# A change to a kernel

A Trainium2 kernel in raw Bass. Each change is traced through the code before it is run; then its result is given, and at the end why.

## The inputs

The reference program's inputs, by name, type and shape:

~~~text
x: float32 [8, 512, 512]
itok_B_0_15: int32 [8]
itok_B_34_63: int32 [8]
fside_Bx16xSxS_0: float32 [8, 16, 512, 512]
itok_B_0_7: int32 [8]
condB_dt: float32 [8]
mask_Bx1xSxS_bk0: bool [8, 1, 512, 512]
L0_cond_down_W: float32 [128, 512]
L0_cond_down_b: float32 [128]
L0_cond_up_W: float32 [512, 128]
L0_cond_up_b: float32 [512]
L0_cond_expert_W: float32 [16, 128, 128]
L0_cond_expert_b: float32 [16, 128]
L0_cond_domain_emb: float32 [16, 128]
L0_cond_ln_gamma: float32 [512]
L0_cond_ln_beta: float32 [512]
L1_cond_W_ada: float32 [512, 1024]
L1_cond_b_ada: float32 [1024]
L1_cond_Wq: float32 [512, 512]
L1_cond_bq: float32 [512]
L1_cond_Wk: float32 [512, 512]
L1_cond_bk: float32 [512]
L1_cond_Wv: float32 [512, 512]
L1_cond_bv: float32 [512]
L1_cond_Wo: float32 [512, 512]
L1_cond_bo: float32 [512]
L1_cond_W1: float32 [512, 2048]
L1_cond_b1: float32 [2048]
L1_cond_W2: float32 [2048, 512]
L1_cond_b2: float32 [512]
L1_cond_g2: float32 [512]
L1_cond_beta2: float32 [512]
L2_cond_Wi: float32 [8, 512, 2048]
L2_cond_bi: float32 [8, 2048]
L2_cond_Wo: float32 [8, 2048, 512]
L2_cond_bo: float32 [8, 512]
L2_cond_gamma: float32 [8, 512]
L2_cond_beta: float32 [8, 512]
L3_cond_A_grid: float32 [2, 512, 512]
L3_cond_B_grid: float32 [3, 512, 512]
~~~

## The kernel

This version passes the check below. Parts that the changes do not touch are left out, as marked.

~~~python
import math
from contextlib import ExitStack
import numpy as np
import concourse.bass as bass
from concourse import mybir
ALU = mybir.AluOpType
ACT = mybir.ActivationFunctionType
F32 = mybir.dt.float32
F16 = mybir.dt.float16
BF16 = mybir.dt.bfloat16
I32 = mybir.dt.int32
U8 = mybir.dt.uint8
LINKS_A = 18
LINKS_B = 134
P = 128
B, S, D = 8, 512, 512
T = S // P
C = D // P
NE0, A = 16, 128
H, HD = 16, 32
G = H // 4
FF = 2048
NF = FF // P
# ... lines 24 to 35 left out
        for key, bank in order:
# ... lines 37 to 55 left out
NR = 3
def pv_parts(u):
    return [(v, kb) for v in range(NQ // 2) for kb in range(T) if 2 * v + 3 + kb // 2 == u]
BESIDE = {0: [("v", 2), ("xT", 0), ("xT", 1)], 1: [("v", 3), ("xT", 2), ("xT", 3)],
          2: [("down",), ("q", 1)], 3: [("expert",), ("k", 1)], 4: [("up", 0), ("up", 1)],
          5: [("R", 0), ("up", 2), ("up", 3)], 6: [("q", 2)], 7: [("k", 2)], 9: [("R", 1)], 10: [("q", 3)],
          11: [("k", 3)], 13: [("R", 2)], 17: [("R", 3)]}
ACT_AFTER = {0: 3, 1: 3, 2: 3, 3: 2, 5: 0, 6: 3, 9: 0, 10: 3, 13: 0, 17: 0}
DVE_AFTER = {4: 2, 5: 2}
ACT_L0 = {8: (("scale0", 0), ("scale0", 1)), 9: (("scale0", 2), ("scale0", 3)),
          13: (("scale1", 0),), 14: (("scale1", 1),), 16: (("scale1", 2), ("scale1", 3))}
DVE_L0 = {5: (("stats0", 0), ("stats0", 1)), 6: (("stats0", 2), ("stats0", 3)),
          10: (("stats1", 0), ("stats1", 1)), 11: (("stats1", 2), ("stats1", 3))}
POOL_L0 = {2: (("up_bias",),), 9: (("rstd", 0),), 10: (("gain0", 0), ("gain0", 1)), 11: (("gain0", 2), ("gain0", 3)),
           14: (("rstd", 1),)}
OF_THIS = ("q", "k", "v", "R")
def attention_slots(final):
    order, ring = [], 0
    for u in range(SLOTS_ALL):
        if u < NQ:
            order += [(("S", u, i), i) for i in range(4)]
        for v, kb in pv_parts(u):
            if v % 2 == 0 and kb == 0:
                order.append((("ctx", v // 2), 7))
        keys = [("T", u - 2, 3)] if 1 < u <= NQ + 1 else []
        keys += [key for key in BESIDE.get(u, []) if not final or key[0] in OF_THIS] + ([("T", u - 1, i) for i in range(3)] if 0 < u <= NQ else [])
        for key in keys:
            order.append((key, 4 + ring % 3))
# ... lines 84 to 89 stand in the diff
    w2 = [(a["W2"][k * P:(k + 2) * P, :].rearrange("(k p) n -> p k n", p=P), k) for k in range(0, NF, 2)]
    return w1[:C] + w2[:2] + w1[C:C + 2] + w2[2:3] + w1[C + 2:] + w2[3:]
def staged(stage, late, i, at):
    v = stage[:, i, :] if i < C else late[:, i - C, :] if i < NS else stage[:, i - NS + 2, :]
    return v if isinstance(at, tuple) else v.rearrange("p (k n) -> p k n", k=2)
def staged_in(stage_in, i):
    if i < NS:
        return stage_in[i], 16
    return stage_in[(2, 3, NS, 0)[i - NS]], 32
def vectors(a, cols):
    return [(cols["g2"][:, :], a["g2"].partition_broadcast(P)), (cols["beta2"][:, :], a["beta2"].partition_broadcast(P)),
            (cols["b1"][:, :], a["b1"]), (cols["dt"][:, :], a["dt"].partition_broadcast(P)),
            (cols["b2"][:, :], a["b2"].partition_broadcast(P)), (cols["idx"][:, :], a["idx2"].rearrange("(o b) -> o b", o=1))]
def attention_order(final):
    order = [(("q", 0), 4), (("k", 0), 5), (("v", 0), 6), (("v", 1), 7)]
    order += attention_slots(final)
    order += [(("x1T", c), 4 + c) for c in range(C)]
    return order + [(("wo", t), t) for t in range(T)]
def is_final(it):
    return isinstance(it, int)
def attention_pass(nc, a, ada_rows, x2_dram, sh):
    stage, late, stage_in, cols, cols_in = sh["stage"], sh["late"], sh["stage_in"], sh["cols"], sh["cols_in"]
    x1T, x1T_split, w_hi, w_split, x2_out = sh["hT"], sh["hT_split"], sh["w_hi"], sh["w_split"], sh["x2_out"]
    banks = Banks(attention_order(False), ("ctx",))
    banks_final = Banks(attention_order(True), ("ctx",), attention_order(False))
    with ExitStack() as ctx:
        def sb(name, shape, dt):
            return ctx.enter_context(nc.sbuf_tensor(name, shape, dt))
        def sem(name):
            return ctx.enter_context(nc.semaphore(name))
# ... lines 120 to 140 left out
        xT = [sb(f"xT_{h}", [P, C, S], F16) for h in ("hi", "lo")]
        q32 = sh["w1_words"][:, 12:16, :]
        k32 = sb("k32", [P, C, S], F32)
        v32 = sb("v32", [P, T, D], F32)
        mask_raw = sb("mask_raw", [P, T, S], U8)
        mask_add = sb("mask_add", [P, T, S], BF16)
        NB = 6
        USES = [len(range(n, 2 * H, NB)) for n in range(NB)]
        bias = stage[:, :, :].rearrange("p n (h s) -> p n h s", h=2)
        tiles = sh["w1_words"][:, 0:4 * NR, :]
        nmax = sb("nmax", [P, 2, 4], F32)
        rsum = sb("rsum", [P, T, H], F32)
        rinv = sb("rinv", [P, T, 4], F32)
        rinv_x = sb("rinv_x", [P, T, P], F32)
        rinv_T = sb("rinv_T", [P, S], F32)
        ctx32 = sb("ctx32", [P, S], F32)
        pT = late[:, :, :].rearrange("p (v i) (t q) -> p v i t q", v=2, t=T)
        hid32 = rinv_T
        hT = [ctx32[:, h * D // 2:(h + 1) * D // 2].bitcast(F16) for h in range(2)]
        RAWS = [tiles[:, 8, :], tiles[:, 9, :]]
        RAWS += [tiles[:, 4 * i:4 * i + 4, :].rearrange("p t s -> p (t s)") for i in range(2)]
        RAWS += [pT[:, 0, 2 * i:2 * i + 2, :, :].rearrange("p i t q -> p (i t q)") for i in range(2)]
        x2t = tiles[:, 1:2 * T:2, :]
        steps_i = sb("steps_i", [P, B], I32)
        steps = sb("steps", [P, B], F32)
        freq = sb("freq", [P, 2], F32)
        ang = sb("ang", [P, C, B], F32)
        turns = sb("turns", [P, C, B], F32)
        emb = sb("emb", [P, C, B], F32)
        w_ada = bias[:, 0:4, :, :].rearrange("p n t s -> p n (t s)")
        b_ada = x1[0:1, 0:2, :].rearrange("p t d -> p (t d)")
        ones_row = sb("ones_row", [1, B], F32)
        rows = x1[0:B, 2:4, :].rearrange("p t d -> p (t d)")
        stats = sb("stats", [P, T, 6], F32)
        mv = sb("mv", [P, T, 2], F32)
        var = sb("var", [P, T], F32)
        rstd = sb("rstd", [P, T], F32)
        shift = sb("shift", [P, T], F32)
        newt = sb("newt", [P, T], F32)
        psum = [ctx.enter_context(nc.psum_tensor(f"bank{i}", [P, S], F32)) for i in range(8)]
        full = [sem(f"bank{i}_full") for i in range(8)]
        raw_in = [sem(f"raw{i}_in") for i in range(6)]
        vec_in = sem("vec_in")
        vec_later_in = sem("vec_later_in")
        dom_in = sem("dom_in")
        dom_clipped = sem("dom_clipped")
        ident_set = sem("ident_set")
        weights_split = sem("weights_split")
        x_in = sem("x_in")
        mask_in = sem("mask_in")
        expert_in = sem("expert_in")
        ada_in = sem("ada_in")
        bias_in = [sem(f"bias{i}_in") for i in range(NB)]
        mask_ready = sem("mask_ready")
        expert_ready = sem("expert_ready")
        x_hi = sem("x_hi")
        x1_hi = sem("x1_hi")
        stats_ready = sem("stats_ready")
        first_full = sem("first_tiles_full")
        weights_hi = sem("weights_hi")
        hid_ready = sem("hid_ready")
        steps_in = sem("steps_in")
        w_ada_in = sem("w_ada_in")
        angles_reduced = sem("angles_reduced")
        emb_ready = sem("emb_ready")
        ada_full = sem("ada_full")
        rows_ready = sem("ada_rows_ready")
        rows_out = sem("ada_rows_out")
        pool_chain = sem("pool_chain")
        pool_carrier = sem("pool_wait_carrier")
        xT_split = sem("xT_split")
# ... lines 212 to 238 left out
        block = ctx.enter_context(nc.Block())
        BEGUN = {"vector": (pT_ready[0], ctx_ready, scored, ctx_split),
                 "scalar": (x2_out, prob_ready, pT_ready[1], v32_ready), "tensor": (pv_done,)}
        base = {s: 1 for sems in BEGUN.values() for s in sems}
        base |= {xT_split: C, hid_ready: 2, y_ready: T, x1T_split: C, x2_ready: T}
        def begin(eng, name):
            for s in BEGUN[name]:
                eng.sem_inc(s, 1)
        def read_by(key):
            name, k = key[0], key[-1] if len(key) > 1 else 0
            return {"xT": (xT_split, C, k), "down": (hid_ready, 2, 0), "expert": (hid_ready, 2, 1),
                    "up": (y_ready, T, k), "x1T": (x1T_split, C, k), "q": (q32_ready, C, k),
                    "k": (k32_ready, C, k), "v": (v32_ready, T, k), "S": (scored, H * T, k),
                    "T": (pT_ready[k // 2], H * T // 2, k % 2), "R": (rinv_T_ready, G, k),
                    "ctx": (ctx_ready, G, k), "wo": (x2_ready, T, k)}[name]
        def place(it, key):
            return (banks_final if is_final(it) else banks).place[key]
        def claim(pe, it, key):
            bank, _, last = place(it, key)
            signal, per, k = read_by(last)
            if last[0] == "S":
# ... lines 260 to 262 left out
            first = (banks_final if is_final(it) else banks).first[key]
            pe.wait_ge(signal, base.get(signal, 0) + it * per + (0 if first else k + 1))
            return psum[bank]
        def arrived(eng, it, key):
            bank, before, _ = place(it, key)
            eng.wait_ge(full[bank], it * banks.uses[bank] + before + 1)
            return psum[bank]
        def full_of(it, key):
            return full[place(it, key)[0]]
        def beside(it, u):
            return [key for key in BESIDE.get(u, []) if not is_final(it) or key[0] in OF_THIS]
        FIRST = [("xT", c) for c in range(C)] + [("down",), ("expert",)] + [("up", t) for t in range(T)]
        FIRST += [("x1T", c) for c in range(C)]
        FIRST_BANK = {key: i if i < 6 else i - 6 for i, key in enumerate(FIRST)}
        def before_it(it):
            return 0 if it is None else it + 1
        def l0_tile(eng, it, key):
            if it is None:
                eng.wait_ge(first_full, FIRST.index(key) + 1)
                return psum[FIRST_BANK[key]]
# ... lines 283 to 293 left out
        def _(sp):
# ... lines 295 to 334 left out
            for dst, src in vectors(a, cols):
                sp.dma_start(dst, src).then_inc(cols_in, 16)
            def sequence(it):
# ... lines 338 to 344 left out
                if is_final(it):
                    sp.wait_ge(x2_out, 1 + 64)
                else:
                    nxt = (it + 1) % B
                    sp.wait_ge(x1_hi, it * C + C)
                    sp.sem_inc(sp_carrier, 1)
                    load_expert(bass.ds(nxt, 1))
                for t in range(T):
                    sp.wait_ge(x1b_ready, it * T + t + 1)
                    sp.sem_inc(sp_carrier, 1)
                    if is_final(it):
# ... lines 356 to 358 left out
                if not is_final(it):
# ... lines 360 to 370 left out
            for i in range(C):
                sp.dma_start(staged(stage, late, i, pieces[i][1]), pieces[i][0]).then_inc(stage_in[i], 16)
            sp.wait_ge(x2_out, 1 + 64)
            sp.dma_start(stage[:, C:C + 2, :].rearrange("p n (h s) -> p (n h) s", h=2),
                         x2_dram[0].rearrange("(t p) d -> p t d", p=P)).then_inc(stage_in[NS], 16)
            sp.wait_ge(pv_done, 1 + B * (NQ // 2))
            for i in range(C, NS):
                sp.dma_start(staged(stage, late, i, pieces[i][1]), pieces[i][0]).then_inc(stage_in[i], 16)
        @block.gpsimd
        def _(pool):
# ... lines 381 to 393 left out
            def rstd_of_norm(base, q, which):
                def link(ins):
                    pool_link(base, ins)
                    pool.sem_inc(pool_carrier, 1)
                pool.wait_ge(stats_ready, q * (2 * T) + (which + 1) * T)
                pool.sem_inc(pool_carrier, 1)
# ... lines 400 to 410 left out
            def gain(it, base, which, t):
                q = before_it(it)
                times, plus = ((ln_g[:, :], ln_b[:, :]), (ada[:, 0, :], ada[:, 1, :]))[which]
                if is_final(it):
                    times, plus = cols["g2"][:, :], cols["beta2"][:, :]
# ... lines 416 to 422 left out
            def sequence(it):
# ... lines 424 to 431 left out
                for u in range(NQ):
                    n = 2 * u
                    pool.wait_ge(bias_in[n % NB], (it * USES[n % NB] + n // NB + 1) * 16)
                    pool.tensor_tensor(bias[:, n % NB, :, :], bias[:, n % NB, :, :],
                                       mask_add[:, u % T, :].unsqueeze(1).to_broadcast([P, 2, S]), ALU.add).then_inc(masked, 1)
                    for part in POOL_L0.get(u, ()):
                        if part[0] == "up_bias" and not is_final(it):
                            up_bias(it)
                        if part[0] == "rstd" and not (is_final(it) and part[1]):
# ... lines 441 to 443 left out
                if is_final(it):
# ... lines 445 to 450 left out
            pool.wait_ge(cols_in, 16 * len(cols))
            sequence(B - 1)
        @block.tensor
        def _(pe):
            begin(pe, "tensor")
            pe.wait_ge(ident_set, 3)
            def three(out, w, x, first, last):
                pe.matmul(out, w[0], x[0], start=first, stop=False)
                pe.matmul(out, w[0], x[1], start=False, stop=False)
                return pe.matmul(out, w[1], x[0], start=False, stop=last)
            def transposes(bank, c):
                for t in range(T):
                    mm = pe.transpose(bank[:, t * P:(t + 1) * P], xin[:, t, c * P:(c + 1) * P], ident[:, :])
                return mm
            def l0_products(it, key):
                q = before_it(it)
                name, i = key[0], key[-1]
                bank = psum[FIRST_BANK[key]] if it is None else claim(pe, it, key)
                if name == "xT":
                    pe.wait_ge(x_in, q * 64 + 64)
                    mm = transposes(bank, i)
                if name == "x1T":
                    pe.wait_ge(ln0_ready if is_final(it) else x1_ready, q * T + T)
                    mm = transposes(bank, i)
                if name == "down":
                    pe.wait_ge(xT_split, q * C + C)
                    for c in range(C):
                        mm = three(bank[:, :], [w[:, c, :] for w in wdown], [x[:, c, :] for x in xT], c == 0, c == C - 1)
                if name == "expert":
                    pe.wait_ge(expert_ready, q + 1)
                    pe.wait_ge(g_split, q + 1)
                    mm = three(bank[:, :], [w[:, :] for w in wexp], hT, True, True)
                if name == "up":
                    pe.wait_ge(e_split, q + 1)
                    mm = three(bank[:, :], [x[:, i * P:(i + 1) * P] for x in hT], [w[:, :] for w in wup], True, True)
                mm.then_inc(first_full if it is None else full_of(it, key), 1)
            def spin(bank, n):
                for _ in range(n):
                    pe.matmul(psum[bank][:, 0:P], ident_bf[:, :], ident_bf[:, :], start=True, stop=True)
            SPINS = {("xT", 0): 64, ("down",): 38, ("expert",): 50, ("up", 0): 26}
# ... lines 491 to 497 left out
            for i in range(2):
                for c in range(C):
                    pe.matmul(psum[6 + i][0:B, :], emb[:, c, :], w_ada[:, c, i * D:(i + 1) * D], start=(c == 0), stop=False)
                pe.wait_ge(ident_set, 4)
                pe.matmul(psum[6 + i][0:B, :], ones_row[:, :], b_ada[:, i * D:(i + 1) * D], start=False, stop=True)\
# ... lines 503 to 506 left out
            for t in range(T):
# ... lines 508 to 510 left out
                for c in range(C):
                    mm = pe.transpose(psum[FIRST_BANK[("x1T", c)]][:, t * P:(t + 1) * P], xin[:, t, c * P:(c + 1) * P],
                                      ident[:, :])
                    if t == T - 1:
                        mm.then_inc(first_full, 1)
            spin(0, 38)
            pe.wait_ge(weights_split, 3)
            def sequence(it):
                def project(key):
# ... lines 520 to 523 left out
                    if key == ("q", 0):
                        for c in range(C):
                            pe.wait_ge(x1_hi, it * C + c + 1)
                            for w in wq:
                                pe.matmul(bank[:, :], w[:, c, 0:P], x1T[0][:, c, :], start=c == 0 and w is wq[0], stop=False)
                        for c in range(C):
                            pe.wait_ge(x1T_split, it * C + c + 1)
                            mm = pe.matmul(bank[:, :], wq[0][:, c, 0:P], x1T[1][:, c, :], start=False, stop=c == C - 1)
                        mm.then_inc(full_of(it, key), 1)
                        return
                    for c in range(C):
                        if name == "v":
                            w, x = [p[:, c, m * P:(m + 1) * P] for p in x1T], [p[:, c, :] for p in wv]
                        else:
                            w = [p[:, c, m * P:(m + 1) * P] for p in (wq if name == "q" else wk)]
                            x = [p[:, c, :] for p in x1T]
                        mm = three(bank[:, :], w, x, c == 0, c == C - 1)
                    mm.then_inc(full_of(it, key), 1)
                def spread(g):
                    bank = claim(pe, it, ("R", g))
                    pe.wait_ge(rinv_ready, it * G + g + 1)
                    for t in range(T):
                        mm = pe.transpose(bank[:, t * P:(t + 1) * P], rinv_x[:, t, :], ident[:, :])
                    mm.then_inc(full_of(it, ("R", g)), 1)
                def scores(u):
# ... lines 549 to 554 left out
                    for i in range(4):
                        bank = claim(pe, it, ("S", u, i))
                        if i >= 2:
                            pe.matmul(bank[:, :], ident_bf[:, :], mask_add[:, j, :], start=True, stop=False)
                    for i in range(4):
                        rows = slice(HD * i, HD * i + HD)
                        pe.matmul(psum[i][:, :], q32[rows, g, j * P:(j + 1) * P], k32[rows, g, :],
                                  start=i < 2, stop=True).then_inc(full[i], 1)
                def values(v, kb):
                    g = v // 2
                    if kb == 0:
                        if v % 2 == 0:
                            claim(pe, it, ("ctx", g))
# ... lines 568 to 570 left out
                    cols = slice((v % 2) * 2 * P, (v % 2) * 2 * P + 2 * P)
                    for i in range(4):
                        h = 4 * g + i
                        mm = pe.matmul(psum[7][HD * i:HD * i + HD, cols], v32[:, kb, h * HD:(h + 1) * HD],
                                       pT[:, v % 2, i, kb, :], start=kb == 0, stop=kb == T - 1)
                    if kb == T - 1:
                        mm.then_inc(pv_done, 1)
                def turn(u, i):
                    pe.wait_ge(prob_ready, 1 + it * HT + 4 * u + i + 1)
                    bank = claim(pe, it, ("T", u, i))
                    for t in range(T):
                        mm = pe.transpose(bank[:, t * P:(t + 1) * P], tiles[:, 4 * (u % NR) + i, t * P:(t + 1) * P],
                                          ident[:, :])
                    mm.then_inc(full_of(it, ("T", u, i)), 1)
                def out_products(c):
# ... lines 586 to 588 left out
                    for t in range(T):
                        if c == 0:
                            claim(pe, it, ("wo", t))
                        mm = three(psum[t][:, :], [x[:, c, t * P:(t + 1) * P] for x in xT],
                                   [p[:, c, :] for p in wo], c == 0, c == C - 1)
                        if c == C - 1:
                            mm.then_inc(full_of(it, ("wo", t)), 1)
                for key in (("q", 0), ("k", 0), ("v", 0), ("v", 1)):
                    project(key)
                for u in range(SLOTS_ALL):
                    if u < NQ:
                        scores(u)
                    if 1 < u <= NQ + 1:
                        turn(u - 2, 3)
                    for key in beside(it, u):
                        if key[0] in ("q", "k", "v"):
                            project(key)
                        elif key[0] == "R":
                            spread(key[1])
                        else:
                            l0_products(it, key)
                    if 0 < u <= NQ:
                        turn(u - 1, 0)
                        turn(u - 1, 1)
                    if u == NQ + 1:
                        out_products(0)
                        out_products(1)
                    for v, kb in pv_parts(u):
                        values(v, kb)
                    if 0 < u <= NQ:
                        turn(u - 1, 2)
                for c in range(C):
# ... lines 621 to 626 stand in the diff
        @block.scalar
        def _(act):
            begin(act, "scalar")
            def l0_part(it, key):
                q = before_it(it)
                if key[0] == "xT":
                    bank = l0_tile(act, it, key)
                    act.activation(xT[0][:, key[1], :], bank[:, :], ACT.Copy).then_inc(x_hi, 1)
                if key[0] == "x1T":
                    bank = l0_tile(act, it, key)
                    act.activation(x1T[0][:, key[1], :], bank[:, :], ACT.Copy).then_inc(x1_hi, 1)
                if key[0] == "down":
                    bank = l0_tile(act, it, key)
                    act.activation(hid32[:, :], bank[:, :], ACT.Gelu, scale=1.0 / WS, bias=down_b[:, :])\
                        .then_inc(hid_ready, 1)
                if key[0] == "expert":
                    act.wait_ge(expert_ready, q + 1)
                    act.wait_ge(g_split, q + 1)
                    bank = l0_tile(act, it, key)
                    act.activation(hid32[:, :], bank[:, :], ACT.Identity, scale=1.0 / WS, bias=exp_bias[:, :])\
                        .then_inc(hid_ready, 1)
                if key[0] in ("scale0", "scale1"):
                    which, t = int(key[0] == "scale1"), key[1]
                    act.wait_ge(rstd_ready, q * 2 + which + 1)
                    act.activation(xin[:, t, :], xin[:, t, :], ACT.Identity, scale=rstd[:, t:t + 1],
                                   bias=shift[:, t:t + 1]).then_inc(scaled1 if which else scaled0, 1)
            def weight_hi(i):
# ... lines 654 to 672 left out
            for i, plus in ((0, 1.0), (1, 0.0)):
                act.wait_ge(ada_full, i + 1)
                act.activation(rows[:, i * D:(i + 1) * D], psum[6 + i][0:B, :], ACT.Identity, bias=plus).then_inc(rows_ready, 1)
            weight_hi(5)
            for c in range(C):
                l0_part(None, ("x1T", c))
            def sequence(it):
                def take(key):
# ... lines 681 to 688 left out
                    elif name == "R":
                        bank = arrived(act, it, key)
                        act.wait_ge(ctx_ready, 1 + it * G + m)
                        if not is_final(it):
# ... lines 693 to 707 left out
                for u in range(SLOTS_ALL):
# ... lines 709 to 722 left out
                    for part in ACT_L0.get(u, ()):
                        if part[0] == "scale0" or not is_final(it):
# ... lines 725 to 728 left out
                for c in range(2):
                    l0_part(it, ("x1T", c))
                context_hi(G - 1)
                for c in range(2, C):
                    l0_part(it, ("x1T", c))
                if is_final(it):
                    for i in range(C):
                        act.wait_ge(stage_in[i], 16)
                        act.activation(sh["w1"][0][:, i, 0:2 * D], stage[:, i, :], ACT.Copy, scale=WS).then_inc(w_hi, 1)
                for t in range(T):
                    act.wait_ge(x2_ready, T + it * T + t + 1)
                    act.dma_start(x2_dram[it, t * P:(t + 1) * P, :], x2t[:, t, :]).then_inc(x2_out, 16)
# ... lines 741 to 744 left out
        def _(dve):
# ... lines 746 to 753 left out
            dve.sem_inc(x2_ready, T)
# ... lines 755 to 783 left out
            def l0_part(link, it, part):
# ... lines 785 to 797 left out
                if name == "xT":
                    bank = psum[FIRST_BANK[part] if it is None else place(it, part)[0]]
                    dve.wait_ge(x_hi, q * C + i + 1)
                    dve.tensor_tensor(xT[1][:, i, :], bank[:, :], xT[0][:, i, :], ALU.subtract).then_inc(xT_split, 1)
                if name in ("g", "e"):
                    dve.wait_ge(hid_ready, q * 2 + (1 if name == "g" else 2))
                    link(dve.tensor_copy(hT[0], hid32[:, :]))
                    dve.tensor_tensor(hT[1], hid32[:, :], hT[0], ALU.subtract)\
                        .then_inc(g_split if name == "g" else e_split, 1)
                if name == "y":
                    bank = l0_tile(dve, it, ("up", i))
# ... lines 809 to 811 left out
                if name in ("stats0", "stats1"):
                    if is_final(it):
# ... lines 814 to 817 left out
                    dve.sem_inc(carrier, 1)
                    dve.bn_aggr(mv[:, i, :], stats[:, i, :]).then_inc(stats_ready, 1)
                if name == "x1T":
                    bank = psum[FIRST_BANK[part] if it is None else place(it, part)[0]]
                    dve.wait_ge(x1_hi, q * C + i + 1)
                    dve.tensor_tensor(x1T[1][:, i, :], bank[:, :], x1T[0][:, i, :], ALU.subtract).then_inc(x1T_split, 1)
# ... lines 824 to 834 left out
            def stats_first(ready):
# ... lines 836 to 840 left out
                dve.sem_inc(carrier, 1)
                for t in range(T):
                    dve.bn_aggr(mv[:, t, :], stats[:, t, :]).then_inc(stats_ready, 1)
            def rstd_first(which):
                dve.wait_ge(stats_ready, which * T + T)
                dve.sem_inc(carrier, 1)
                link(dve.tensor_scalar(var[:, :], mv[:, :, 1], 1e-5, None, ALU.add))
                rsqrt_steps(dve, link, var[:, :], rstd[:, :], newt[:, :], rstd[:, :].bitcast(I32), var[:, :].bitcast(I32))
                dve.sem_inc(rstd_ready, 1)
            def norm_first(which, tiles):
                times, plus = ((ln_g[:, :], ln_b[:, :]), (ada[:, 0, :], ada[:, 1, :]))[which]
                for t in tiles:
# ... lines 853 to 855 left out
                    dve.sem_inc((scaled0, scaled1)[which], 1)
# ... lines 857 to 872 left out
            for c in range(C):
                l0_part(link, None, ("x1T", c))
# ... lines 875 to 877 left out
            def sequence(it):
# ... lines 879 to 882 left out
                def take(key):
# ... lines 884 to 888 left out
                    part = {"xT": ("xT", m), "down": ("g",), "expert": ("e",), "up": ("y", m)}.get(name)
                    if part:
                        l0_part(link, it, part)
                def context(g):
# ... lines 893 to 895 left out
                    dve.tensor_tensor(ctx32[:, :], psum[7][:, :], rinv_T[:, :], ALU.mult).then_inc(ctx_ready, 1)
# ... lines 897 to 903 left out
                if not is_final(it):
                    l0_part(link, it, ("expert_weights",))
                for u in range(SLOTS_ALL):
                    if u == 0:
                        dve.wait_ge(x2_out, 1 + it * 64)
                    for i in range(5):
# ... lines 910 to 913 left out
                        if i < 4 and u < NQ:
                            half = n // 2
                            bank = arrived(dve, it, ("S", u, i))
# ... lines 917 to 920 left out
                            dve.sem_inc(carrier, 1)
# ... lines 922 to 943 left out
                    for part in DVE_L0.get(u, ()):
                        if part[0] == "stats0" or not is_final(it):
                            l0_part(link, it, part)
                for c in range(2):
                    l0_part(link, it, ("x1T", c))
                context_lo(G - 1)
                for c in range(2, C):
                    l0_part(link, it, ("x1T", c))
                if is_final(it):
                    for i in range(C):
                        dve.wait_ge(w_hi, i + 1)
                        dve.scalar_tensor_tensor(out=sh["w1"][1][:, i, 0:2 * D], in0=stage[:, i, :], scalar=WS,
                                                 in1=sh["w1"][0][:, i, 0:2 * D], op0=ALU.mult, op1=ALU.subtract).then_inc(w_split, 1)
# ... lines 957 to 974 left out
def ffn_pass(nc, a, x2_dram, out, sh):
    stage, late, stage_in, cols, cols_in = sh["stage"], sh["late"], sh["stage_in"], sh["cols"], sh["cols_in"]
    w1, xT, w_hi, w_split = sh["w1"], sh["hT"], sh["w_hi"], sh["w_split"]
# ... lines 978 to 982 left out
    for n in range(STEPS):
# ... lines 984 to 987 left out
        in_ring(("up", n))
# ... lines 989 to 993 left out
    with ExitStack() as ctx:
        def sb(name, shape, dt):
            return ctx.enter_context(nc.sbuf_tensor(name, shape, dt))
        def sem(name):
            return ctx.enter_context(nc.semaphore(name))
        w2 = [sb(f"w2_{h}", [P, NF, D], F16) for h in ("hi", "lo")]
        wl = [sb(f"wl_{h}", [P, NW, 2 * D], F16) for h in ("hi", "lo")]
        raw = stage[:, 0:2, :]
        prod = stage[:, 2:4, :].rearrange("p n (h d) -> p (n h) d", h=2)
        tmp, outt = (stage[:, i, :].rearrange("p (h d) -> p h d", h=2) for i in (4, 5))
        x2_first = stage[:, C:C + 2, :].rearrange("p n (h d) -> p (n h) d", h=2)
        ident = sb("ident2", [P, P], F32)
        dmat = sb("dmat", [P, 10, P], F16)
        bi = sb("bi", [P, NF], F32)
        g2, beta2, b2, b1, dt, idx = (cols[n] for n in ("g2", "beta2", "b2", "b1", "dt", "idx"))
        l2_rows = sb("l2_rows", [P, 3, D], F32)
        x2n, x2 = (late[:, i:i + 2, :].rearrange("p n (h d) -> p (n h) d", h=2) for i in (0, 2))
        h2 = sb("h2", [P, T, D], F32)
        f = sb("f", [P, T, D], F32)
        g32 = sb("g32", [P, 2, S], F32)
        gT = [sb(f"g2T_{h}", [P, 4, S], F16) for h in ("hi", "lo")]
        grid = sb("grid", [P, 3, D], F32)
        halo_w = sb("halo_w", [8, P], F16)
        halo = sb("halo", [8, T, D], F16)
        vsp, msp = ([late[:, i + j, :].bitcast(F16).rearrange("p (t d) -> p t d", t=T) for j in range(2)] for i in (4, 6))
        edge = sb("edge", [P, 4], F32)
        last_grid = [w.rearrange("p c f -> p (c f)").bitcast(F32).rearrange("p (h t d) -> p h t d", h=2, t=T)[:, half, :, :]
                     for w in (w1[0][:, :, :], w1[1][:, :, :]) for half in range(2)] + [prod[:, :, :]]
        last_prod = [w[:, :, :].rearrange("p k d -> p (k d)").bitcast(F32) for w in w2]
        last_ghost = sb("last_ghost", [P, 6], F32)
        half_id, minus_half_id, minus_id = (x2[:, 0, i * P:(i + 1) * P] for i in range(3))
        stats = sb("stats2", [P, T, 6], F32)
        mv = sb("mv2", [P, T, 2], F32)
        var = sb("var2", [P, T], F32)
        rstd = sb("rstd2", [P, T], F32)
        newt = sb("newt2", [P, T], F32)
        psum = [ctx.enter_context(nc.psum_tensor(f"ffn_bank{i}", [P, S], F32)) for i in range(8)]
        full = [sem(f"ffn_bank{i}_full") for i in range(8)]
        idx_clipped = sem("idx_clipped")
        dmat_in = sem("dmat_in")
        halo_in = sem("halo_in")
        ident_set = sem("ffn_ident_set")
        zeroed = sem("zeroed")
        x2_in = sem("x2_in")
        rows_in = sem("rows_in")
        chunk_in = [sem(f"chunk{i}_in") for i in range(2)]
        chunk_hi = sem("chunk_hi")
        chunk_split = sem("chunk_split")
        alpha_in = sem("alpha_grids_in")
        beta_in = sem("beta_grids_in")
        hi_done = sem("ffn_hi_done")
        h2T_split = sem("h2T_split")
        x3T_split = sem("x3T_split")
        gelu_ready = sem("gelu_ready")
        g_split = sem("ffn_g_split")
        down_done = sem("down_done")
        acc_full = sem("acc_full")
        x3_ready = sem("x3_ready")
        x3b_ready = sem("x3b_ready")
        r_ready = sem("r_ready")
        x2b_ready = sem("x2b_ready")
        h2_ready = sem("h2_ready")
        f_ready = sem("f_ready")
        alpha_prod = sem("alpha_prod")
        v_ready = sem("v_ready")
        grid_hi = sem("grid_hi")
        alpha_done = sem("alpha_done")
        beta_prod = sem("beta_prod")
# ... lines 1062 to 1077 left out
        block = ctx.enter_context(nc.Block())
# ... lines 1079 to 1081 left out
        def begin(eng, name):
            for s in BEGUN[name]:
                eng.sem_inc(s, 1)
        def is_first(it):
            return isinstance(it, int) and it == 0
        def claim(pe, it, key):
            bank, _, last = banks.place[key]
            k = last[1]
            signal, per = {"h2T": (h2T_split, C), "x3T": (x3T_split, C), "up": (gelu_ready, STEPS),
                           "L3": (sum_ready, T)}[last[0]]
            if last[0] == "L3":
                if not is_first(it) and not banks.first[key]:
                    pe.wait_ge(signal, base[signal] + (it - 1) * per + k + 1)
                elif not is_first(it):
                    pe.wait_ge(signal, base[signal] + (it - 1) * per)
            elif not is_first(it) or not banks.first[key] or signal in base:
                pe.wait_ge(signal, base.get(signal, 0) + it * per + (0 if banks.first[key] else k + 1))
            return psum[bank]
        def arrived(eng, it, key):
            bank, before, _ = banks.place[key]
            eng.wait_ge(full[bank], it * banks.uses[bank] + before + 1)
            return psum[bank]
        def full_of(key):
            return full[banks.place[key][0]]
# ... lines 1106 to 1108 left out
        for i, (src, at) in enumerate(weight_pieces(a)):
            if isinstance(at, tuple):
                width = slice(at[1] * 1024, (at[1] + 1) * 1024)
                PIECES.append((src, staged(stage, late, i, at), w1[0][:, at[0], width], w1[1][:, at[0], width]))
            else:
                PIECE_OF_ROW[at] = i
                PIECES.append((src, staged(stage, late, i, at), w2[0][:, at:at + 2, :], w2[1][:, at:at + 2, :]))
        HALF_OF_W1 = 1 + max(i for i, (_, at) in enumerate(weight_pieces(a)) if isinstance(at, tuple))
# ... lines 1117 to 1133 left out
        def _(sp):
            for i in range(NS, len(PIECES)):
                if i < NS + 2:
                    sp.wait_ge(w_split, i - NS + 3)
                else:
                    sp.wait_ge(x2b_ready, T)
                signal, _ = staged_in(stage_in, i)
# ... lines 1141 to 1144 left out
            def sequence(it):
                e = sp.value_load(idx[0:1, 0:1] if is_first(it) else idx[0:1, bass.ds(it, 1)], min_val=0, max_val=NE2 - 1)
# ... lines 1147 to 1149 left out
                def load_rows():
                    if not is_first(it):
# ... lines 1152 to 1154 left out
                def load_next_x2():
                    sp.wait_ge(x2b_ready, it * T + T)
                    if is_first(it):
                        sp.wait_ge(w_split, C + 2)
# ... lines 1159 to 1168 left out
                if not is_first(it):
# ... lines 1170 to 1202 left out
        def _(pool):
# ... lines 1204 to 1209 left out
            pool.wait_ge(cols_in, 16 * len(cols))
            pool.wait_ge(stage_in[NS], 16)
            pool.wait_ge(w_split, 2 * C)
            for t in range(T):
                move_x2(pool, x2_first, t)
            def sequence(it):
                if not is_first(it):
# ... lines 1217 to 1233 left out
        def stencil(pe, bank, t, rows_beside, begins=True):
            terms = []
            for m, parts in ((0, vsp), (5, msp)):
                diag = m + (0 if t == 0 else 2 if t == T - 1 else 1)
                for blk, tt in ((diag, t), (m + 3, t - 1), (m + 4, t + 1)):
                    if 0 <= tt < T and not (rows_beside and tt != t):
                        terms += [(dmat[:, blk, :], part[:, tt, :]) for part in parts]
            if rows_beside:
                terms.append((halo_w[:, :], halo[:, t, :]))
            for i, (w, x) in enumerate(terms):
                mm = pe.matmul(bank[:, :], w, x, start=begins and i == 0, stop=(i == len(terms) - 1))
            return mm
        def last_views(t):
            v = last_prod[t % 2]
            ext = [v[:, i * (D + 2):(i + 1) * (D + 2)] for i in range(3)]
            plain = [v[:, 3 * (D + 2) + i * D:3 * (D + 2) + (i + 1) * D] for i in range(2)]
            return ext, plain
        @block.tensor
        def _(pe):
            def three(out, w, x, first, last):
                pe.matmul(out, w[0], x[0], start=first, stop=False)
                pe.matmul(out, w[0], x[1], start=False, stop=False)
                return pe.matmul(out, w[1], x[0], start=False, stop=last)
            def h2_transposes(bank, c):
                for t in range(T):
                    mm = pe.transpose(bank[:, t * P:(t + 1) * P], h2[:, t, c * P:(c + 1) * P], ident[:, :])
                return mm
# ... lines 1261 to 1270 stand in the diff
                        if n % NF == 0:
                            if n:
                                pe.wait_ge(x3T_split, it * C + c + 1)
                            elif not is_first(it):
                                pe.wait_ge(h2T_split, it * C)
                        w = [x[:, c, k * P:(k + 1) * P] for x in w1] if n < NF else \
                            [x[:, k % NW, c * P:(c + 1) * P] for x in wl]
                        mm = three(bank[:, :], w, [x[:, c, :] for x in xT], c == 0, c == C - 1)
                    mm.then_inc(full_of(("up", n)), 1)
                def down(n):
                    k = n % NF
                    if is_first(it) and n in PIECE_OF_ROW:
                        pe.wait_ge(w_split, PIECE_OF_ROW[n] + 1)
                    pe.wait_ge(g_split, 1 + it * STEPS + n + 1)
                    w = [x[:, k, :] for x in w2] if n < NF else [x[:, k % NW, D:2 * D] for x in wl]
                    for t in range(T):
                        if n == 0 and t == 0:
                            pe.wait_ge(r_ready, 1 + it * T)
                        mm = three(psum[t][:, :], [x[:, n % 4, t * P:(t + 1) * P] for x in gT], w, k == 0, k == NF - 1)
                        if k == NF - 1:
                            mm.then_inc(acc_full, 1)
                    if k < NF - 1:
                        mm.then_inc(down_done, 1)
                def run_stencil(t):
                    bank = claim(pe, it, ("L3", t))
                    if is_first(it):
                        pe.sem_inc(full_of(("L3", t)), 1)
# ... lines 1298 to 1302 left out
                    stencil(pe, bank, t, True).then_inc(full_of(("L3", t)), 1)
                for half in range(2):
                    if half:
                        if is_first(it):
                            pe.wait_ge(ident_set, 2)
                        run_stencil(0)
                        for t in range(T):
                            pe.wait_ge(x3_ready, it * T + T)
                            for c in range(C):
                                mm = pe.transpose(psum[c][:, t * P:(t + 1) * P], x2[:, t, c * P:(c + 1) * P], ident[:, :])
                                if t == T - 1:
                                    mm.then_inc(full_of(("x3T", c)), 1)
                        run_stencil(1)
                    for n in range(half * NF, half * NF + NF):
                        up(n)
# ... lines 1318 to 1321 left out
                    if half:
                        pe.wait_ge(h2_ready, it * T + T)
                        for c in range(C):
                            h2_transposes(claim(pe, it, ("h2T", c)), c).then_inc(full_of(("h2T", c)), 1)
# ... lines 1326 to 1330 left out
            def last_stencil(t):
                pe.wait_ge(last_split, min(T, t + 2))
                stencil(pe, psum[t], t, False, False).then_inc(full[t], 1)
            pe.wait_ge(r_ready, 1 + B * T)
            pe.wait_ge(last_id_ready, 3)
            for t in range(T):
# ... lines 1337 to 1340 left out
                for i, (w, x) in enumerate(terms):
                    mm = pe.matmul(psum[t][:, :], w, x, start=i == 0, stop=False)
                mm.then_inc(last_beta_read, 1)
# ... lines 1344 to 1358 left out
        def _(act):
            begin(act, "scalar")
            def piece_hi(i):
                _, src, hi, _ = PIECES[i]
                act.wait_ge(*staged_in(stage_in, i))
                act.activation(hi, src, ACT.Copy, scale=WS).then_inc(w_hi, 1)
            act.wait_ge(cols_in, 16 * len(cols))
            def sequence(it):
# ... lines 1367 to 1370 left out
                for n in range(STEPS):
# ... lines 1372 to 1375 left out
                    bank = arrived(act, it, ("up", n))
# ... lines 1377 to 1380 left out
                    if is_first(it):
                        if n == 1:
                            act.wait_ge(sh["x2_out"], 1 + B * 64)
# ... lines 1384 to 1392 left out
                    if n in ALPHA and not is_first(it):
                        alpha_hi(act, prev, ALPHA.index(n))
                    if n in SUM and not is_first(it):
# ... lines 1396 to 1412 left out
        def _(dve):
# ... lines 1414 to 1422 left out
            def norm_stats(link, src, tiles):
# ... lines 1424 to 1426 left out
                dve.sem_inc(carrier, 1)
# ... lines 1428 to 1497 left out
            dve.wait_ge(cols_in, 16 * len(cols))
            dve.tensor_scalar(idx[:, :], idx[:, :], 0, NE2 - 1, ALU.max, ALU.min).then_inc(idx_clipped, 1)
            def piece_lo(i):
                _, src, hi, lo = PIECES[i]
                dve.wait_ge(w_hi, i + 1)
                dve.scalar_tensor_tensor(out=lo, in0=src, scalar=WS, in1=hi, op0=ALU.mult, op1=ALU.subtract).then_inc(w_split, 1)
            def sequence(it, link):
                prev = it - 1
                def lo_of(key, k, c, signal):
                    dve.wait_ge(hi_done, it * 2 * C + k + 1)
                    dve.tensor_tensor(xT[1][:, c, :], psum[banks.place[key][0]][:, :], xT[0][:, c, :], ALU.subtract)\
                        .then_inc(signal, 1)
                for n in range(STEPS):
                    if n == NF:
                        for t in range(T):
                            dve.wait_ge(acc_full, it * 2 * T + t + 1)
                            dve.wait_ge(x2b_ready, it * T + t + 1)
                            dve.scalar_tensor_tensor(out=x2[:, t, :], in0=psum[t][:, :], scalar=1.0 / WS,
# ... lines 1516 to 1518 left out
                    if n in SUM and not is_first(it):
# ... lines 1520 to 1526 left out
                    if is_first(it):
# ... lines 1528 to 1535 left out
                    if not is_first(it):
# ... lines 1537 to 1551 left out
                for t in range(T):
                    dve.wait_ge(acc_full, it * 2 * T + T + t + 1)
                    dve.wait_ge(x3b_ready, it * T + t + 1)
                    dve.scalar_tensor_tensor(out=f[:, t, :], in0=psum[t][:, :], scalar=1.0 / WS, in1=x2[:, t, :],
# ... lines 1556 to 1596 left out
                mark(dve.tensor_tensor(m0, last_grid[0][:, t, :], x, ALU.mult))
                w = tmp[:, 0, :]
                link(dve.tensor_tensor(w, m1[:, 2:D + 2], m1[:, 0:D], ALU.subtract))
                dve.scalar_tensor_tensor(out=w, in0=w, scalar=0.5, in1=m0, op0=ALU.mult, op1=ALU.subtract)\
                    .then_inc(last_w_ready, 1)
                dve.wait_ge(last_m2_hi, t + 1)
                dve.tensor_tensor(msp[1][:, t, :], m2, msp[0][:, t, :], ALU.subtract)
                dve.wait_ge(last_w_hi, t + 1)
                dve.tensor_tensor(vsp[1][:, t, :], w, vsp[0][:, t, :], ALU.subtract).then_inc(last_split, 1)
            for t in range(T + 2):
                if t < T:
                    last_products(t)
                if t >= 2:
                    dve.wait_ge(full[t - 2], B + 1)
                    dve.wait_ge(out_ready, 1 + (B - 1) * T + t - 2)
                    dve.scalar_tensor_tensor(out=tmp[:, 1, :], in0=psum[t - 2][:, :], scalar=dt[:, B - 1:B],
                                             in1=f[:, t - 2, :], op0=ALU.mult, op1=ALU.add).then_inc(step_ready, 1)
def four_layers(nc, a, out):
    ada_rows = nc.dram_tensor("ada_rows", (B, 2 * D), F32).ap()
    x2 = nc.dram_tensor("x2_rows", (B, S, D), F32).ap()
    with ExitStack() as ctx:
        stage = ctx.enter_context(nc.sbuf_tensor("stage", [P, 6, 2 * D], F32))
        late = ctx.enter_context(nc.sbuf_tensor("late", [P, 8, 2 * D], F32))
        shapes = [(n, [P, D], F32) for n in ("g2", "beta2", "b2")] + [("b1", [P, NF], F32), ("dt", [P, B], F32), ("idx", [1, B], I32)]
        cols = {n: ctx.enter_context(nc.sbuf_tensor(n, shape, dtype)) for n, shape, dtype in shapes}
        stage_in = [ctx.enter_context(nc.semaphore(f"stage{i}_in")) for i in range(NS + 1)]
        w1_words = ctx.enter_context(nc.sbuf_tensor("w1_words", [P, 16, D], F32))
        w1 = [w1_words[:, 8 * i:8 * i + 8, :].rearrange("p n d -> p (n d)").bitcast(F16).rearrange("p (c f) -> p c f", c=C)
# ... lines 1625 to 1631 stand in the diff
def stencil_blocks():
    d1, d2 = np.zeros((S, S)), np.zeros((S, S))
    for i in range(1, S - 1):
        d1[i, i - 1:i + 2] = -0.5, 0, 0.5
        d2[i, i - 1:i + 2] = 0.5, -1, 0.5
    d1[0, :3] = -1.5, 2, -0.5
    d1[-1, -3:] = 0.5, -2, 1.5
    d2[0, :4] = 1, -2.5, 2, -0.5
    d2[-1, -4:] = -0.5, 2, -2.5, 1
    cut = [m[i * P:(i + 1) * P, j * P:(j + 1) * P].T
           for m in (d1, d2) for i, j in ((0, 0), (1, 1), (T - 1, T - 1), (1, 0), (1, 2))]
    return np.stack(cut, 1).astype(np.float16)
def halo_weights():
    w = np.zeros((8, P), np.float16)
    w[:, 0][:4] = -0.5, -0.5, 0.5, 0.5
    w[4:, P - 1] = 0.5
    return w
def laid_out(inputs):
    w = {n: np.ascontiguousarray(np.asarray(v)) for n, v in inputs.items()}
    col = lambda v: v.reshape(-1, P).T
    half = D // 2
    a = {
        "x": w["x"], "dom": w["itok_B_0_15"], "steps": w["itok_B_34_63"], "idx2": w["itok_B_0_7"],
        "dt": w["condB_dt"], "bias": w["fside_Bx16xSxS_0"], "mask": w["mask_Bx1xSxS_bk0"][:, 0],
        "freqs": col(np.exp(np.arange(half, dtype=np.float32) * np.float32(-math.log(10000.0) / (half - 1)))),
        "dmat": stencil_blocks(), "halo": halo_weights(),
        "exp_WT": w["L0_cond_expert_W"].transpose(0, 2, 1),
        "exp_vec": np.stack([w["L0_cond_expert_b"], w["L0_cond_domain_emb"]], -1),
# ... lines 1660 to 1675 left out
def kernel(**inputs):
# ... lines 1677 to 1682 left out
    out = nc.dram_tensor("out", (B, S, D), F32, kind="ExternalOutput").ap()
    four_layers(nc, a, out)
    return run_bass_kernel_spmd(nc, [arrays], core_ids=[0]).results[0]["out"]
~~~

## The check

Each version is built for the chip and then run in the instruction-level simulator with its race detector on. The run must end, and the outputs must be finite and agree with the reference within bounds. A version can fail by a data race, a semaphore race, a deadlock, NaN or inf, wrong values, a read of memory that it has not written, or a refusal by the build. The simulator fills memory that was never written with NaN and refuses most reads of bytes that still belong to an earlier tile. The race detector takes semaphore waits and drains, with what follows from them, as order. Queue order serves between TensorE's matmuls and transposes, except in the row-tile case below; on another engine it does not order a compute instruction's write after an earlier compute instruction's read, whatever the distance. It also counts as data races, when nothing orders them, two engines on one PSUM bank and 32-partition quadrant, reads included; two matmuls from different row tiles of one tiling mode into one bank and quadrant; and two Pool instructions in which different Q7 cores both read or both write the same 16 partitions, the cores being counted from each operand's start partition. A wait on an engine's compute instruction covers its earlier compute instructions. Most reads of SBUF or PSUM bytes last written under another tensor's name are refused, padding included.

## Change 1, to the kernel above

~~~diff
--- before.py
+++ after.py
@@ -84,6 +84,7 @@
             ring += 1
     return order
 NS = 12
+AHEAD = 4
 PIECE_AT = {0: (4, 5), **{n: (n + 5,) for n in range(1, 11)}}
 def weight_pieces(a):
     w1 = [(a["W1"][c * P:(c + 1) * P, half * 1024:(half + 1) * 1024], (c, half)) for half in range(2) for c in range(C)]
@@ -621,6 +622,15 @@
                     l0_products(it, ("x1T", c))
                 out_products(2)
                 out_products(3)
+                if is_final(it):
+                    for n in range(AHEAD):
+                        for c in range(C):
+                            if n == 0:
+                                pe.wait_ge(x1T_split, (it + 2) * C)
+                                pe.wait_ge(w_split, c + 1)
+                            mm = three(psum[4 + n][:, :], [w[:, c, n * P:(n + 1) * P] for w in sh["w1"]],
+                                       [x[:, c, :] for x in x1T], c == 0, c == C - 1)
+                        mm.then_inc(sh["ups_ahead"], 1)
             with pe.Fori(0, B - 1) as it:
                 sequence(it)
             sequence(B - 1)
@@ -1261,10 +1271,14 @@
             pe.wait_ge(sh["hT_split"], (B + 1) * C)
             def sequence(it):
                 def up(n):
+                    if is_first(it) and n < AHEAD:
+                        pe.wait_ge(sh["ups_ahead"], n + 1)
+                        pe.sem_inc(full_of(("up", n)), 1)
+                        return
                     bank = claim(pe, it, ("up", n))
                     k = n % NF
-                    if is_first(it) and n in (0, NF // 2):
-                        pe.wait_ge(w_split, C if n == 0 else HALF_OF_W1)
+                    if is_first(it) and n == NF // 2:
+                        pe.wait_ge(w_split, HALF_OF_W1)
                     if n >= NF:
                         pe.wait_ge(chunk_split, 1 + it * NF + k + 1)
                     for c in range(C):
@@ -1625,7 +1639,7 @@
               for i in range(2)]
         hT = [ctx.enter_context(nc.sbuf_tensor(f"hT_{h}", [P, C, S], F16)) for h in ("hi", "lo")]
         sh = {"stage": stage, "late": late, "cols": cols, "w1_words": w1_words, "w1": w1, "hT": hT, "stage_in": stage_in}
-        for n in ("cols_in", "hT_split", "w_hi", "w_split", "x2_out"):
+        for n in ("cols_in", "hT_split", "w_hi", "w_split", "x2_out", "ups_ahead"):
             sh[n] = ctx.enter_context(nc.semaphore(n))
         attention_pass(nc, a, ada_rows, x2, sh)
         ffn_pass(nc, a, x2, out, sh)
~~~

### Trace

1. The hunks in order.
   - `AHEAD = 4`: a new constant.
   - Attention tensor block, final iteration only, after `out_products(3)`: 4 groups of 4 × `three` matmuls. They read `sh["w1"]` and `x1T`, write attention `psum[4..7]`, wait on `x1T_split` and `w_split`, and increment `ups_ahead` once per group.
   - FFN `up(n)`: for the first iteration and n < 4 it waits on `ups_ahead`, increments `full_of(("up", n))` from the PE queue and returns, without a claim or matmuls.
   - FFN `w_split` wait: the n == 0 case is removed, n == NF // 2 stays.
   - Outer scope: one more semaphore, `ups_ahead`.

2. `AHEAD` and the loops. `n` runs 0..3 and `psum[4 + n]` gives banks 4, 5, 6, 7, all within 8. The weight slice `w[:, c, n * P:(n + 1) * P]` ends at column 512. Each `w1` half has 2048 columns per c. The output is [128, 512] fp32, one full bank. Stationary [128,128] F16 and moving `x1T[h][:, c, :]` [128, 512] F16 are legal, and the same operand pairing appears in FFN `up` as `[x[:, c, k * P:(k + 1) * P] for x in w1]` with `xT = sh["hT"]`, which is also `x1T`. The arithmetic is the same.

3. Is `x1T` complete and from the right rows? The prologue increments `x1T_split` C = 4 times (`l0_part(link, None, ("x1T", c))`). Each of the 8 iterations adds 4 more. With it = 7, `(it + 2) * C` = 36 = 4 + 32, which is the final total. FFN waits `hT_split` for (B + 1) * C = 36 before its own ups, the same number. The value is reached only after the final transposes, which wait on `ln0_ready`.

4. Are banks 4..7 free? The order ends with `(("x1T", c), 4 + c)`, so the x1T transposes were the last use. Their readers are the ACT copy `x1T[0]` and the DVE subtract. DVE waits `x1_hi` before each subtract, so count 36 follows both readers on all four banks. The "ctx" use of bank 7 precedes the x1T 3 claim. `out_products` writes `psum[t]`, t = 0..3. No same-bank conflict is found here.

5. Are the weights ready? DVE in the final iteration writes `sh["w1"][1][:, i, 0:2 * D]` after `w_hi >= i + 1` and increments `w_split`. Columns 0:1024 cover 0:512. For c = 0..3 the waits are 1..4, in the n == 0 trip. Later trips follow on the same queue. `w_hi` precedes `w_split`, so both halves are covered.

6. Can the new waits hang? ACT does x1T copies, then `stage_in[i]`, then the `w_hi` copies, then the x2 output. DVE does the x1T subtracts, then the `w_split` writes, then later work. None of these printed steps needs `ups_ahead`, and the PE has issued all `out_products` before reaching the new waits. `w_split` in the attention pass reaches exactly C = 4. No cycle appears.

7. Accumulation flags. For each bank the first matmul has `start=c == 0`, the last `stop=c == C - 1`. Groups for different n are in different banks. PSUM flags of one never clear another.

8. FFN semaphores. `ups_ahead` goes 1..4, with one incrementing engine. The wait for n + 1 on PE is followed by the PE's own `sem_inc(full_of(("up", n)), 1)`. The Trainium skill's PSUM page warns that an increment by a sequencer instruction does not signal matmul completion, but here the preceding wait is on a matmul's own increment, so completion of group n comes first. The totals of `full` are as before: one per up. `up(4)` claims through `gelu_ready`, whose values are unchanged.

9. The removed wait `w_split >= C`. From n = 4 to 7 the FFN ups read columns 512..1023 of `w1`. Those were written by the same attention DVE instructions (0:1024), and the PE already waited for `w_split` 4 in the added block. n = 8 = NF // 2 keeps `HALF_OF_W1`. Closed.

10. Who reads the products, and under which name? The attention banks are `nc.psum_tensor(f"bank{i}", [P, S], F32)`, opened in the `ExitStack` of `attention_pass`. The added matmuls write these: `bank4`..`bank7`. The stack closes when `attention_pass` returns. `ffn_pass` opens `nc.psum_tensor(f"ffn_bank{i}", [P, S], F32)`, eight fresh tensors over the same PSUM.

11. Consumer for n = 0: `bank = arrived(act, it, ("up", n))`, which returns `psum[bank]` of the FFN list, thus an `ffn_bank` tensor. The diff changes neither `arrived` nor the allocation. In the first iteration no FFN matmul writes that tensor before this read: `up(0)` returns early, and `down(0)` needs `g_split`, which stands downstream of the gelu. Even if `place[("up", 0)]` is bank 4 (the ring lines are left out), the bytes were last written under `bank4`. If it is another bank, the data is not there at all. The check refuses most reads of bytes last written under another tensor's name.

12. Might the names be shared, as for other data crossing the passes? `stage`, `late`, `cols`, `w1_words` and `hT` are allocated in `four_layers` and handed through `sh`, so they keep one name. `sh` gains only the semaphore `ups_ahead`, no PSUM tensor. The suspicion is not closed by any printed line. On the chip itself the bits would survive, since nothing clears PSUM, but the simulator's ownership rule applies.

13. Space and semaphore supply. No SBUF is added. One semaphore is added; the printed FFN ones come to 39 and the outer 19, beside those in lines 1062 to 1077. That leaves room in `ffn_pass` unless the hidden lines hold very many more, which sixteen lines are unlikely to do.

14. Weighing. Counts, bank reuse, weight readiness and accumulation all close. The one fault is the handover of four PSUM banks from `bank4..7` to `ffn_bank*`. It is met on every schedule, at the first ACT read of up 0 in the FFN pass, before any output value exists. The forecast is a refused read of bytes that belong to another tensor.

Verdict before the run: it reads memory that it has not written, or goes out of bounds (chance of passing: 8 in 100).

### Result

The version read memory that it had not written, or went out of bounds.

~~~text
RuntimeError: Attempt to read data for psum tensor ffn_bank4 (id: 13) accessed memory that's potentially conflicting with
  - bank4 (line 181, 
~~~

## Trying a fix

Step 11 found this fault: the read names `ffn_bank4` (id 13), the bytes belong to `bank4`, allocated at line 181, and the message is cut there. All eight banks need one set of names from `four_layers`, as PSUM has no room for a second set.

~~~diff
--- before.py
+++ after.py
@@ -179,5 +179,5 @@
         shift = sb("shift", [P, T], F32)
         newt = sb("newt", [P, T], F32)
-        psum = [ctx.enter_context(nc.psum_tensor(f"bank{i}", [P, S], F32)) for i in range(8)]
+        psum = sh["psum"]
         full = [sem(f"bank{i}_full") for i in range(8)]
         raw_in = [sem(f"raw{i}_in") for i in range(6)]
@@ -1038,5 +1038,5 @@
         rstd = sb("rstd2", [P, T], F32)
         newt = sb("newt2", [P, T], F32)
-        psum = [ctx.enter_context(nc.psum_tensor(f"ffn_bank{i}", [P, S], F32)) for i in range(8)]
+        psum = sh["psum"]
         full = [sem(f"ffn_bank{i}_full") for i in range(8)]
         idx_clipped = sem("idx_clipped")
@@ -1642,4 +1642,5 @@
         for n in ("cols_in", "hT_split", "w_hi", "w_split", "x2_out", "ups_ahead"):
             sh[n] = ctx.enter_context(nc.semaphore(n))
+        sh["psum"] = [ctx.enter_context(nc.psum_tensor(f"bank{i}", [P, S], F32)) for i in range(8)]
         attention_pass(nc, a, ada_rows, x2, sh)
         ffn_pass(nc, a, x2, out, sh)
~~~

The early products are then written and read under one name. PSUM still holds exactly eight banks, and no semaphore wait or count changes. The open risk is the left-out ring: ups 0 to 3 must sit in banks 4 to 7. The message confirms only that `ffn_bank4` meets `bank4`, and the four ups are likely consecutive in the ring. A race hidden by the early stop is possible but less likely. Chance of passing: 85 in 100.

The patched version passed the check.

The pass confirms the handover under one name and, by the right values, the guessed places of ups 0 to 3; the patched version was not run on a chip. Waits and matmuls are unchanged, so the program does the same work in the same order: the patch only makes ownership explicit and quiets the check. "All eight banks need one set of names" is too strong: only banks 4 to 7 carry products across, and sharing those four, with four local ones per pass, would also fit.

## Why change 1 failed

The deciding rule is the check's: most reads of bytes last written under another tensor's name are refused, even where both names cover the same bank.

Before the change `up(0)` to `up(3)` wrote the FFN banks themselves, through `claim` and `three`, so the writer and the reader used one list.

On a chip the failing version would likely have been right (not run): the message places `ffn_bank4` over `bank4`, the Trainium skill's PSUM page says that nothing resets PSUM data within a process, and the repair, which leaves the semaphores and matmuls alone, passes. Only the checker objects.

The trace in hindsight. The forecast was right. Steps 10 and 11 decided it, by following the name of the written bank to the reader. Step 4 is false in "The order ends with `(("x1T", c), 4 + c)`": the order ends with `(("wo", t), t)` for banks 0 to 3. The x1T entries are still the last printed use of banks 4 to 7, so its result stands. Recounts of 36, of 39 and 19 semaphores, and of columns 512 to 1023 agree. Step 8's "`up(4)` claims through `gelu_ready`" and step 11's bank for up 0 rested on left-out ring lines. The message confirms the overlap for bank 4, and the patched version settles that the handover, the waits and the semaphore supply suffice under the check.

To carry over. When a change moves a producer across a pass boundary and leaves the consumer behind, check that both use the same tensor object, PSUM banks included, and not merely the same bank number in two separately allocated lists.
